# A change to a kernel

A Trainium2 kernel in Tile. Each change is traced through the code before it is run; then its result is given, and at the end why.

## The inputs

From the reference program:

~~~python
kernel_name = 'mk_decoder_preln_d1_seqx_r8_3b52e6'
~~~

The reference program's inputs, by name, type and shape:

~~~text
x: float32 [16, 64, 256]
ctx_512: float32 [16, 64, 64]
L0_attn_wq_codes: float32 [256, 2048]
L0_attn_wq_scales: float32 [8, 2048]
L0_attn_bq: float32 [2048]
L0_attn_wk_codes: float32 [256, 2048]
L0_attn_wk_scales: float32 [8, 2048]
L0_attn_bk: float32 [2048]
L0_attn_wv_codes: float32 [256, 2048]
L0_attn_wv_scales: float32 [8, 2048]
L0_attn_bv: float32 [2048]
L0_attn_wo_codes: float32 [2048, 256]
L0_attn_wo_scales: float32 [64, 256]
L0_attn_bo: float32 [256]
L0_xattn_Wq: float32 [2048, 256]
L0_xattn_w_kc_q: float32 [16, 128, 192]
L0_xattn_w_kc_kv: float32 [16, 128, 64]
L0_xattn_W_qr: float32 [16, 192, 64]
L0_xattn_W_kr: float32 [16, 64, 64]
L0_xattn_Wo: float32 [256, 2048]
L0_ffn_Wg: float32 [16, 256]
L0_ffn_W1: float32 [16, 176, 256]
L0_ffn_W3: float32 [16, 176, 256]
L0_ffn_W2: float32 [16, 256, 176]
L0_ffn_Ws1: float32 [352, 256]
L0_ffn_Ws3: float32 [352, 256]
L0_ffn_Ws2: float32 [256, 352]
~~~

## The kernel

This version passes the check below. Parts that the changes do not touch are left out, as marked.

~~~python
from contextlib import ExitStack, contextmanager
import concourse.bass as bass
import concourse.tile as tile
from concourse import mybir
from concourse.masks import make_identity
from concourse._compat import with_exitstack
F32 = mybir.dt.float32
F32R = mybir.dt.float32r
U32 = mybir.dt.uint32
I32 = mybir.dt.int32
AF = mybir.ActivationFunctionType
ALU = mybir.AluOpType
AX = mybir.AxisListType
B, S, D = 16, 64, 256
NT = B * S
NI = NT // 128
NH, HD = 16, 128
GH = 2
NG = NH // GH
DC, DCQ, R = 64, 192, 64
HQ = DCQ // 2
NQ = NH // 4
E, INTER, NGRP, TOPK, TOPKG = 16, 176, 4, 4, 2
SLOTS = 384
SHI = 2 * INTER
EPS = 1e-5
W_UP = 2 * 3 * 128
W_COLS = W_UP + 2 * D
ROW = D + E
BIG = 1e38
FAR = 65536.0
PIECES = (
# ... lines 33 to 40 left out
BLOCK_HEADS = ((0, 1), (1, 2), (2, 3))
EARLY = {7: 1, 8: 1, 9: 1, 10: 1, 11: 1, 12: 1, 14: 1, 15: 2, 16: 2, 17: 1, 18: 2}
RAW = {"wq": 1024, "wkq": 768, "wqr": 768, "wkr": 256, "wkv": 256, "wot": 1024}
@with_exitstack
def decoder_layer(ctx: ExitStack, tc: tile.TileContext, a: dict, out: bass.AP):
    nc = tc.nc
    PSUM = bass.MemoryType.PSUM
    const = ctx.enter_context(tc.tile_pool(name="const", bufs=1))
    acts = ctx.enter_context(tc.tile_pool(name="acts", bufs=1))
    small = ctx.enter_context(tc.tile_pool(name="small", bufs=3))
    dram = ctx.enter_context(tc.tile_pool(name="dram", bufs=1, space=bass.MemoryType.DRAM))
    ps_mm = ctx.enter_context(tc.tile_pool(name="ps_mm", bufs=4, space=PSUM))
    ps_at = ctx.enter_context(tc.tile_pool(name="ps_at", bufs=2, space=PSUM))
    ps_av = ctx.enter_context(tc.tile_pool(name="ps_av", bufs=2, space=PSUM))
    xw = ctx.enter_context(tc.tile_pool(name="xw", bufs=2))
    def mm_tile(rows=128, cols=512):
        return ps_mm.tile([128, 512], F32, tag="mm", name="mm")[:rows, :cols]
    def at_tile(shape):
        return ps_at.tile(shape, F32, tag="at", name="at")
    def av_tile():
        return ps_av.tile([128, 512], F32, tag="av", name="av")
    @contextmanager
    def after(*instructions):
        with ExitStack() as order:
            for ins in instructions:
                order.enter_context(tc.issue_after(ins))
            yield
    def matmuls(ps, pairs):
        for n, (l, r) in enumerate(pairs):
            m = nc.tensor.matmul(ps, lhsT=l, rhs=r, start=(n == 0), stop=(n == len(pairs) - 1))
        return m.ins
    def three(left, right):
        return [(left[0], right[0]), (left[0], right[1]), (left[1], right[0])]
    def parts_of(src, hi, lo, eng=None):
        nc.scalar.copy(hi, src)
        return (eng or nc.vector).tensor_tensor(lo, src, hi, ALU.subtract).ins
    x_pairs = [acts.tile([128, 2, D], F32, tag=f"x{n}", name=f"x{n}") for n in range(NI // 2)]
    x = [t[:, i, :] for t in x_pairs for i in range(2)]
    for i in range(4):
        (nc.scalar if i % 2 else nc.sync).dma_start(
            out=x[i], in_=a["x"][i * 128 : (i + 1) * 128, :]
        )
# ... lines 83 to 87 left out
    ident = const.tile([128, 128], F32, tag="ident", name="ident")
    make_identity(nc, ident)
    idle = av_tile()
    def turn_idly(times):
        for n in range(times):
            nc.tensor.transpose(idle[:, n % 4 * 128 : n % 4 * 128 + 128], ident, ident)
    turn_idly(22)
    half_power = const.tile([128, 4], F32, tag="half_power", name="half_power")
    nc.gpsimd.memset(half_power, -0.5)
    bqkv = const.tile([128, 3, NH], F32, tag="bqkv", name="bqkv")
    bo = const.tile([128, D], F32, tag="bo", name="bo")
    rope_q = const.tile([128, 3, 4, S], F32, tag="rope_q", name="rope_q")
    rope_k = const.tile([128, 2, DC], F32, tag="rope_k", name="rope_k")
    pts = [const.tile([128, 8, 2, S], F32, tag=f"pt{n}", name=f"pt{n}") for n in range(3)]
    zeros = const.tile([128, D], F32, tag="zeros", name="zeros")
    for t in (*pts, zeros):
        nc.gpsimd.memset(t, 0.0)
    n_pt, pn_turned = [0], []
    def load_constants():
        nc.sync.dma_start(out=bo, in_=a["bo"].partition_broadcast(128))
        nc.sync.dma_start(out=rope_q, in_=a["rope_q"])
        nc.sync.dma_start(out=rope_k, in_=a["rope_k"])
    variances, rstds, shifts, highs, lows = [], [], [], [], []
    norms, scaled, turned, silus, exps, softened = [], [], [], [], [], []
    def layernorm_t(which, halves=(0, 1), rows=None, meanwhile=None):
        xn_t = []
        order = ExitStack()
        for half in halves:
            mv = small.tile([128, 4, 2], F32, tag="ln_mv", name="ln_mv")
            for k in range(4):
                st = small.tile([128, 6], F32, tag="ln_st", name="ln_st")
# ... lines 119 to 122 left out
            var = small.tile([128, 4], F32, tag="ln_var", name="ln_var")
# ... lines 124 to 126 left out
            rstd = small.tile([128, 4], F32, tag="ln_rstd", name="ln_rstd")
            rstds.append(nc.gpsimd.tensor_tensor(rstd, var, half_power, ALU.pow).ins)
            shift = small.tile([128, 4], F32, tag="ln_shift", name="ln_shift")
# ... lines 130 to 138 left out
            for k in range(4):
                t = rows[k] if rows else small.tile([128, D], F32, tag="ln_x", name="ln_x", bufs=4)
# ... lines 141 to 155 left out
            parts = [
                acts.tile([128, 2, 512], F32R, tag=f"xn{half}{n}", name=f"xn{half}{n}_{which}")
# ... lines 158 to 183 left out
    xd = dram.tile([TOPK * NT + (E - 1) * SLOTS, ROW], F32, tag="xd", name="xd")
    yd = dram.tile([(E - 1) * SLOTS + TOPK * NT, D], F32, tag="yd", name="yd")
    def side_by_side(sent, others):
        for other in others:
            tc.declare_no_dep(sent, other, reason="each writes rows of its own")
        others.append(sent)
    def behind(read, writes):
        for w in writes:
            tc.add_manual_dep(
                read,
                w.name,
                mybir.DependencyInfo(mybir.DependencyClass.Sync, mybir.DependencyReason.DATA),
                reason="it reads rows of each",
            )
    def clear_slots(part, parts):
        n_in, n_out = (E - 1) * SLOTS, TOPK * NT
        for rows, first, n, p in ((xd, n_out, n_in, 80), (yd, n_in, n_out, 128)):
# ... lines 201 to 210 left out
        )
    def weight_parts(src, t, w, down_lo):
        nc.sync.dma_start(out=t, in_=src)
        nc.scalar.copy(w[0], t)
        for eng, cols in (
            (nc.vector, slice(0, W_UP)),
            (down_lo, slice(W_UP, W_COLS)),
        ):
            eng.tensor_tensor(w[1][:, cols], t[:, cols], w[0][:, cols], ALU.subtract)
        return w
    def expert_up(w, xs, n):
        ps = [mm_tile(cols=n) for _ in range(3)]
        return ps, [expert_up_part(k, w, xs, t) for k, t in enumerate(ps)][-1]
    def expert_up_part(k, w, xs, ps):
        pairs = []
        for c in range(2):
            cols = slice((c * 3 + k) * 128, (c * 3 + k + 1) * 128)
            pairs += three([p[:, cols] for p in w], [p[:, c, :] for p in xs])
        return matmuls(ps, pairs)
# ... lines 230 to 242 left out
    with ExitStack() as attn:
        soft = attn.enter_context(tc.tile_pool(name="soft", bufs=3))
        raw = attn.enter_context(tc.tile_pool(name="raw", bufs=1))
        xc = attn.enter_context(tc.tile_pool(name="xc", bufs=1))
        def softmax(sc, scale, eng=None):
            shape = [128, 8, S]
            m = small.tile([128, 8], F32, tag="sm_m", name="sm_m")
            nc.vector.tensor_reduce(m, sc, AX.X, ALU.max)
            p = soft.tile(shape, F32, tag="p", name="p")
            s = small.tile([128, 8], F32, tag="sm_s", name="sm_s")
# ... lines 253 to 264 left out
            pn = soft.tile(shape, F32, tag="pn", name="pn")
# ... lines 266 to 270 left out
            return pn
        def transposed(pn):
            ps = at_tile([128, 8, S])
            for n in range(4):
                last = nc.tensor.transpose(
                    ps[:, 2 * n : 2 * n + 2, :].rearrange("p a q -> p (a q)"),
                    pn[:, 2 * n : 2 * n + 2, :].rearrange("p a k -> p (a k)"),
                    ident,
                )
            pn_turned[:] = [last.ins]
            pt = pts[n_pt[0] % len(pts)]
            n_pt[0] += 1
            nc.scalar.copy(pt[:S, :, 0, :], ps[:S])
            pn_turned.append(nc.scalar.copy(pt[S:, :, 1, :], ps[S:]).ins)
            return pt
        kv = xc.tile([128, NI, DC], F32, tag="kv", name="kv")
        kv_bd = xc.tile([128, B, 2, S], F32, tag="kv_bd", name="kv_bd")
        def raw_tile(tag, shape):
            n = shape[1] * shape[2]
            t = raw.tile([128, RAW[tag]], F32, tag=tag, name=tag)
            return t[: shape[0], :n].rearrange("p (a b) -> p a b", a=shape[1])
# ... lines 292 to 299 left out
            def table(k, cols):
                return rope_k[:, k : k + 1, cols].broadcast_to([128, NI, cols.stop - cols.start])
# ... lines 302 to 324 left out
        def quad_steps(qd, weights, pool):
# ... lines 326 to 340 left out
            w_s = pool.tile([128, 3, 2, 2, DC], F32, tag="w_s", name="w_s")
            nc.gpsimd.memset(w_s, 0.0)
            yield
            w_q = [
                pool.tile([128, 2, 2, 4 * HQ], F32R, tag=f"w_q{n}", name=f"w_q{n}")
# ... lines 346 to 385 left out
            w_o = [pool.tile([128, 2, D], F32R, tag=f"w_o{n}", name=f"w_o{n}") for n in range(2)]
# ... lines 387 to 399 left out
        weights, quad_loads = {}, []
        def early_steps():
            yield from context_steps()
            yield from quad_steps(0, weights, xw)
            yield from quad_steps(1, weights, xw)
        early = early_steps()
        with tc.tile_pool(name="sw", bufs=2, side="right") as sw, tc.tile_pool(name="sa", bufs=2, side="right") as sa:
            loads, upto_head, loaded, mults, adds = [], [], {}, {}, []
            def load_weights(gr, names):
                for n in names:
                    k = "qkvo".index(n)
                    code = sw.tile([128, 2, 256], F32, tag="code", name="code", bufs=3)
                    scale = sw.tile([128, 2, 256], F32, tag="scale", name="scale", bufs=3)
                    nc.sync.dma_start(out=code, in_=a["codes"][gr, :, k])
                    load = nc.sync.dma_start(
                        out=scale,
                        in_=a["scales"][gr, :, k].unsqueeze(1).broadcast_to([16, 8, 2, 256]),
                    )
                    loads.append(load.ins)
                    loaded.setdefault(gr, {})[n] = code, scale
            def multiply(gr, names, *order):
                for n in names:
                    w = sw.tile([128, 2, 256], F32R, tag=f"w{n}", name=f"w{n}")
                    eng = nc.vector if n in "qk" or n == "v" and gr == 0 else nc.gpsimd
                    with after(*order):
                        mults[n] = eng.tensor_tensor(w, *loaded[gr].pop(n), ALU.mult).ins
                    ws.setdefault(gr, {})[n] = w
            ws = {}
            def values_of(w):
                v = sa.tile([128, NI, GH * HD], F32, tag="v", name="v")
# ... lines 430 to 442 left out
            def head_qk(w, h, begun=None):
                qk = begun or [sa.tile([128, NT], F32, tag=f"{n}T", name=f"{n}T") for n in "qk"]
                if begun:
                    with after(head_qk_part(w, h, qk, 1, 0, xn_t[0])):
                        for which in range(2):
                            head_qk_part(w, h, qk, which, 1, xn_t[1])
                    return qk
                for which in range(2):
                    for half in range(2):
                        head_qk_part(w, h, qk, which, half, xn_t[half])
                return qk
# ... lines 454 to 487 left out
            def head_values(v, pt, h):
                k0 = (h % GH) * HD
                o = [sa.tile([128, NT], F32R, tag=f"o{n}", name=f"o{n}", bufs=4) for n in range(2)]
# ... lines 491 to 508 left out
            def project(w, os, tiles=range(NI)):
                for i in tiles:
                    ps = mm_tile(cols=D)
                    cols = slice(i * 128, (i + 1) * 128)
                    matmuls(
                        ps,
                        [(os[k][n][:, cols], w["o"][:, k, :]) for k in range(GH) for n in range(2)],
                    )
                    nc.vector.tensor_tensor(x[i], ps, x[i], ALU.add)
            vs, qks, pns, os, drawn, put_off = {}, {}, {}, {}, {}, []
            begun = []
            def first_queries(xn_h):
                with after(turned[-1]):
                    turn_idly(14)
                load_weights(0, "qk")
                multiply(0, "q", variances[1])
                multiply(0, "k", scaled[3], lows[1])
                nc.sync.dma_start(out=bqkv, in_=a["bqkv"])
                load_weights(0, "v")
                begun.extend(sa.tile([128, NT], F32, tag=f"{n}T", name=f"{n}T") for n in "qk")
                return head_qk_part(ws[0], 0, begun, 0, 0, xn_h)
# ... lines 530 to 581 left out
        fs = ctx.enter_context(
            tc.tile_pool(name="fs", bufs=1, side="right", reuse_waits="tile")
        )
        normed = [None, None]
        upto = fs.tile([128, 128], F32, tag="upto", name="upto")
        ones = fs.tile([128, 128], F32, tag="ones", name="ones")
        first_slot = fs.tile([128, 4, E], F32, tag="first_slot", name="first_slot")
        carry = fs.tile([128, 4 * E], F32, tag="carry", name="carry")
        spill = fs.tile([128, TOPK, NI], F32, tag="spill", name="spill")
        wg_p = fs.tile([128, 2, 2, E], F32R, tag="wg_p", name="wg_p")
        ws2_p = [fs.tile([128, 3, D], F32R, tag=f"ws2{n}", name=f"ws2{n}") for n in range(2)]
        ws13_p = []
        logits = [fs.tile([128, 4, E], F32, tag=f"lg{h}", name=f"lg{h}") for h in range(2)]
        over = [fs.tile([128, 4, E], F32, tag=f"over{h}", name=f"over{h}") for h in range(2)]
        selected = [fs.tile([128, 4, E], F32, tag=f"sel{h}", name=f"sel{h}") for h in range(2)]
        places = [fs.tile([128, 4, E], F32, tag=f"nth{h}", name=f"nth{h}") for h in range(2)]
        slots = [fs.tile([128, TOPK, 4], F32, tag=f"slot{h}", name=f"slot{h}") for h in range(2)]
        row_of = fs.tile([128, NI], F32, tag="row_of", name="row_of")
        targets = [fs.tile([128, TOPK, 4], U32, tag=f"to{h}", name=f"to{h}") for h in range(2)]
        before = fs.tile([128, NI + 1, E], F32, tag="before", name="before")
        def load_shared(raw_of):
# ... lines 603 to 615 left out
            for n in range(2):
                t = xw.tile([128, 2, 2, 4 * HQ], F32R, tag=f"w_q{n}", name=f"ws13{n}")
# ... lines 618 to 627 left out
        def token_rows(half):
            return [rows[half][k // 2][:, k % 2, :D] for k in range(4)]
        rows = [None, None]
        sent_rows, sent_for = [], [[] for _ in range(TOPK)]
        def best(vals, n, sel):
            m = sel.shape[2]
            top = fs.tile([128, 4, 8], F32, tag="top", name="top")
            left = fs.tile(list(vals.shape), F32, tag=f"left{m}", name=f"left{m}")
            for k in range(4):
                nc.vector.max(top[:, k, :], vals[:, k, :])
            nc.vector.memset(top[:, :, n:], -3 * BIG)
            for k in range(4):
                nc.vector.match_replace(left[:, k, :], top[:, k, :], vals[:, k, :], 3 * BIG)
            nc.vector.tensor_tensor(sel, left[:, :, :m], vals[:, :, :m], ALU.not_equal)
        def choices(nth, sel):
            ch = fs.tile([128, TOPK, 4, E], F32, tag="ch", name="ch")
            for k in range(TOPK):
                nc.vector.scalar_tensor_tensor(
                    ch[:, k], nth, k + 1.0, sel, ALU.is_equal, ALU.mult
                )
            return ch
        def choose(half):
# ... lines 650 to 665 left out
            groups = fs.tile([128, 4, NGRP + 6], F32, tag="groups", name="groups", bufs=2)
            nc.vector.memset(groups, -3 * BIG)
            nc.vector.tensor_reduce(groups[:, :, :NGRP], by_group, AX.X, ALU.max)
            limit = fs.tile([128, 4, NGRP], F32, tag="limit", name="limit")
            best(groups, TOPKG, limit)
            nc.vector.tensor_scalar(limit, limit, 2 * BIG, -BIG, ALU.mult, ALU.add)
            cand = fs.tile([128, 4, E + 4], F32, tag="cand", name="cand", bufs=2)
# ... lines 673 to 691 left out
            back = fs.tile([128, 4], F32, tag="back", name="back")
# ... lines 693 to 713 left out
            slot = fs.tile([128, 4, E], F32, tag="slot", name="slot")
# ... lines 715 to 718 left out
            of = fs.tile([128, TOPK, 4, E], F32, tag="of", name="of")
# ... lines 720 to 726 left out
        def send(half, choices=range(TOPK), waits=()):
            to = targets[half]
            for k in choices:
                for i in range(4):
                    sent = nc.gpsimd.indirect_dma_start(
                        out=xd[: TOPK * NT + (E - 1 - k) * SLOTS],
                        out_offset=bass.IndirectOffsetOnAxis(ap=to[:, k, i : i + 1], axis=0),
                        in_=rows[half][i // 2][:, i % 2, :],
                        in_offset=None,
                    ).ins
                    side_by_side(sent, sent_rows)
                    sent_for[k].append(sent)
                    behind(sent, waits)
        def slots_are_short():
            ps = av_tile()[:, :E]
            nc.tensor.matmul(ps, lhsT=ones, rhs=before[:, NI, :], start=True, stop=True)
            most = fs.tile([128, 1], F32, tag="most", name="most")
            nc.vector.tensor_reduce(most, ps[:, : E - 1], AX.X, ALU.max)
            short = fs.tile([128, 1], I32, tag="short", name="short")
            nc.vector.tensor_scalar(short, most, SLOTS + 0.5, None, ALU.is_gt)
            return nc.values_load(short[:1], min_val=0, max_val=1)
        def weights_without_slot(half, p):
            w = over[half]
            nc.vector.tensor_tensor(w, w, selected[half], ALU.mult)
            nc.vector.tensor_tensor(w, w, p, ALU.mult)
            return w
        def weights_of_choices(half):
            shape = [128, 4, E]
            lg = logits[half]
            m = fs.tile([128, 4], F32, tag="r_m", name="r_m")
            nc.vector.tensor_reduce(m, lg, AX.X, ALU.max)
            p = fs.tile(shape, F32, tag=f"r_p{half}", name=f"r_p{half}")
            nc.vector.tensor_tensor(p, lg, m.unsqueeze(2).broadcast_to(shape), ALU.subtract)
            exps.append(nc.scalar.activation(p, p, AF.Exp).ins)
            s = fs.tile([128, 4], F32, tag="r_s", name="r_s")
            nc.vector.tensor_reduce(s, p, AX.X, ALU.add)
            nc.vector.reciprocal(s, s)
            nc.vector.tensor_tensor(p, p, s.unsqueeze(2).broadcast_to(shape), ALU.mult)
            sel = selected[half]
            last = fs.tile([128, 4], F32, tag=f"cl{half}", name=f"cl{half}")
            nc.vector.tensor_tensor(last, sel[:, :, E - 1], p[:, :, E - 1], ALU.mult)
            nth = fs.tile(shape, F32, tag="slot", name="nth_back")
            nc.vector.tensor_tensor(
                nth, places[half], sel[:, :, E - 1 :].broadcast_to(shape), ALU.add
            )
            ch = choices(nth, sel)
            kept = fs.tile(shape, F32, tag="slot", name="kept")
            nc.vector.scalar_tensor_tensor(kept, over[half], 0.5, p, ALU.is_lt, ALU.mult)
            nc.vector.tensor_tensor(
                ch, ch, kept.unsqueeze(1).broadcast_to([128, TOPK, 4, E]), ALU.mult
            )
            w = fs.tile([128, TOPK, 4], F32, tag=f"cw{half}", name=f"cw{half}")
            nc.vector.tensor_reduce(w, ch, AX.X, ALU.add)
            return w, last, p
        def shared_up(half, k, pool):
            n = min(128, SHI - k * 128)
            cols = slice(k * 128, k * 128 + n)
            ps = []
            for w in range(2):
                t = mm_tile(rows=n)
                pairs = []
                for c in range(2):
                    pairs += three(
                        [p[:, w, c, cols] for p in ws13_p], [p[:, c, :] for p in normed[half]]
                    )
                matmuls(t, pairs)
                ps.append(t)
            g = pool.tile([128, 512], F32, tag=f"rt{k % 2}0", name="sg")[:n]
            silus.append(nc.scalar.activation(g, ps[0], AF.Silu).ins)
            if half == 0:
                return g, ps[1]
            h = pool.tile([128, 512], F32, tag=f"rt{k % 2}1", name="sh")[:n]
            nc.scalar.copy(h, ps[1])
            return g, h
        def shared_hidden(k, g, up, pool, h_p=None):
            n = min(128, SHI - k * 128)
            h = pool.tile([128, 512], F32, tag=f"rt{k % 2}0", name="sgh")[:n]
            nc.vector.tensor_tensor(h, up, g, ALU.mult)
            h_p = [
                t[:n]
                for t in h_p
                or [
                    pool.tile([128, 512], F32R, tag=f"c_t{m}", name=f"sh{m}", bufs=4)
                    for m in range(2)
                ]
            ]
            lows.append(parts_of(h, h_p[0], h_p[1]))
            return h_p
        def shared_output(half, hs):
            for k in range(4):
                ps = mm_tile(cols=D)
                cols = slice(k * 128, (k + 1) * 128)
                pairs = []
                for t, h_p in enumerate(hs):
                    n = min(128, SHI - t * 128)
                    pairs += three([p[:, cols] for p in h_p], [w[:n, t, :] for w in ws2_p])
                matmuls(ps, pairs)
                i = half * 4 + k
                nc.vector.tensor_tensor(x[i], ps, x[i], ALU.add)
        def add_last(half, k, ps):
            i = half * 4 + k
            nc.vector.scalar_tensor_tensor(
                x[i], ps, routed[half][1][:, k : k + 1], x[i], ALU.mult, ALU.add
            )
        routed = []
        with (
            tc.tile_pool(name="xb", bufs=1, reuse_waits="tile") as xb,
            tc.tile_pool(name="xa", bufs=2, reuse_waits="tile") as xa,
        ):
            def rope_table(t, k):
                return rope_q[:, t, k : k + 1, :].broadcast_to([128, 8, S])
            def rotated_queries(w_q, half, roped):
                for t in range(3):
                    m = []
                    for ab in range(2):
                        ps = mm_tile()
                        cols = slice(t * 128, (t + 1) * 128)
                        pairs = []
                        for c in range(2):
                            pairs += three(
                                [w[:, c, ab, cols] for w in w_q],
                                [p[:, c, :] for p in xn_t[half]],
                            )
                        asked = matmuls(ps, pairs)
                        ps3 = ps.rearrange("p (b s) -> p b s", s=S)
                        for k in range(2):
                            mt = xa.tile(
                                [128, 8, S], F32, tag=f"rt{ab}{k}", name=f"rt{ab}{k}"
                            )
                            factors = nc.vector.tensor_tensor(
                                mt, ps3, rope_table(t, 2 * ab + k), ALU.mult
                            )
                            m.append(mt)
                    for ab, (one, two, op) in enumerate(
                        ((m[0], m[3], ALU.subtract), (m[2], m[1], ALU.add))
                    ):
                        r = xa.tile([128, 512], F32, tag=f"roped{t}{ab}", name=f"roped{t}{ab}", bufs=1)
                        nc.gpsimd.tensor_tensor(
                            r.rearrange("p (b s) -> p b s", s=S), one, two, op
                        )
                        roped.append(r)
                    roped_last[0] = factors.ins
                    yield asked
            def pair_queries(w_s, roped, roped_done=()):
                ps, products = [mm_tile() for _ in range(2)], []
                left = [4 if h in (1, 2) else 2 for h in range(4)]
                first = [True] * 4
                for t in range(3):
                    for ab in range(2):
                        for blk in range(2):
                            h = BLOCK_HEADS[t][blk]
                            left[h] -= 1
                            products.append(
                                nc.tensor.matmul(
                                    ps[h // 2][(h % 2) * 64 : (h % 2) * 64 + 64],
                                    lhsT=w_s[:, t, blk, ab, :],
                                    rhs=roped[2 * t + ab],
                                    start=first[h],
                                    stop=left[h] == 0,
                                ).ins
                            )
                            first[h] = False
                behind(products[0], roped_done)
                q_rs = []
                for pr in range(2):
                    q_r = xa.tile([128, 512], F32, tag="q_r", name="q_r", bufs=2)
                    nc.scalar.copy(q_r, ps[pr])
                    q_rs.append(q_r)
                return q_rs, products[-1]
            def pair_scores(q_r, half, eng):
                sc = at_tile([128, 8, S])
                sc4 = sc.rearrange("p (h g) s -> p h g s", h=2)
                for g in range(2):
                    for pp in range(2):
                        for par in range(2):
                            b = 4 * g + 2 * par + pp
                            last = nc.tensor.matmul(
                                sc4[par * 64 : par * 64 + 64, :, 2 * g + pp, :],
                                lhsT=q_r[:, b * S : (b + 1) * S],
                                rhs=kv_bd[:, half * 8 + b],
                                start=True,
                                stop=True,
                            )
                return softmax(sc, None, eng), last.ins
            def pair_context(pt, half):
                av = av_tile()
                for k in range(4):
                    for hp in range(2):
                        last = nc.tensor.matmul(
                            av[hp * 64 : hp * 64 + 64, k * 128 : (k + 1) * 128],
                            lhsT=kv[:, half * 4 + k, :],
                            rhs=pt[:, 4 * hp + k].rearrange("p a q -> p (a q)"),
                            start=True,
                            stop=True,
                        )
                c_t = [
                    xa.tile([128, 512], F32R, tag=f"c_t{n}", name=f"c_t{n}", bufs=4)
                    for n in range(2)
                ]
                parts_of(av, c_t[0], c_t[1])
                return c_t, last.ins
            def cross_project(w_o, c_ts, half, last):
                for k in range(4):
                    ps = (av_tile()[:, :D] if last else mm_tile(cols=D))
                    cols = slice(k * 128, (k + 1) * 128)
                    pairs = []
                    for pr in range(2):
                        pairs += three(
                            [c[:, cols] for c in c_ts[pr]], [w[:, pr, :] for w in w_o]
                        )
                    m = matmuls(ps, pairs)
                    i = half * 4 + k
                    nc.vector.tensor_tensor(x[i], ps, x[i], ALU.add)
                return m
            def dense_weights():
                parts = [
                    xw.tile([128, 2, 2, 4 * HQ], F32R, tag=f"w_q{n}", name=f"w_last{n}")
                    .rearrange("p a b c -> p (a b c)")[:, :W_COLS]
                    for n in range(2)
                ]
                up = xb.tile([128, 3, 2, 2, DC], F32, tag="w_s", name="w_last_up")
                down = xb.tile([128, 2, D], F32, tag="w_o0", name="w_last_down")
                for t, cols in (
                    (up.rearrange("p a b c d -> p (a b c d)"), slice(0, W_UP)),
                    (down.rearrange("p a b -> p (a b)"), slice(W_UP, W_COLS)),
                ):
                    nc.sync.dma_start(out=t, in_=a["W123"][E - 1][:, cols])
                    parts_of(t, parts[0][:, cols], parts[1][:, cols])
                return parts
            def dense_up(half, *order):
                ps = []
                for k in range(3):
                    ps.append(mm_tile())
                    with after(order[k]):
                        expert_up_part(k, w_last, normed[half], ps[k])
                g, up, g2, up2 = (
                    xa.tile([128, 512], F32, tag=f"roped{t}", name=f"dense{t}", bufs=1)
                    for t in ("00", "01", "20", "21")
                )
                silus.append(nc.scalar.activation(g, ps[0], AF.Silu).ins)
                nc.scalar.copy(up, ps[1])
                silus.append(nc.scalar.activation(g2[64:], ps[2][:64], AF.Silu).ins)
                nc.scalar.copy(up2[64:], ps[2][64:])
                return g, up, g2, up2
            def dense_gated(g, up, g2, up2):
                h_p = [
                    xa.tile([128, 512], F32R, tag=f"roped1{n}", name=f"dense1{n}", bufs=1)
                    for n in range(2)
                ]
                h_p.append(xa.tile([128, 512], F32R, tag="q_r", name="dense2"))
                nc.vector.tensor_tensor(g, up, g, ALU.mult)
                parts_of(g, h_p[0], h_p[1])
                nc.vector.tensor_tensor(g2[:64], up2[64:], g2[64:], ALU.mult)
                parts_of(g2[:64], h_p[2][:64], h_p[2][64:])
                return h_p
            def dense_out(h_p, half, tiles, add):
                for k in tiles:
                    ps = av_tile()[:, :D]
                    expert_output(ps, w_last, h_p, slice(k * 128, k * 128 + 128))
                    add(half, k, ps)
            xn_t = xn_t2
            units = [(0, 0), (1, 0), (0, 1), (2, 0), (3, 0), (1, 1), (2, 1), (3, 1)]
            late = {1: quad_steps(2, weights, xb), 3: quad_steps(3, weights, xw)}
            prep = iter(())
            roped, pns = {}, {}
            roped_last, projected = [None], None
            for n in range(len(units) + 2):
                here = range(len(units))
                if n in late:
                    prep = late[n]
                    next(prep)
                roped[n] = []
                qd, half = units[min(n, len(units) - 1)]
                rotate = iter(rotated_queries(weights[qd][0], half, roped[n]) if n in here else ())
                with after(*([projected] if n < len(units) and projected else [])):
                    pts_n = [transposed(pn) for pn in pns.pop(n - 2, ())]
                if n < len(units):
                    roped_done = list(roped_last)
                    order = [m for m in [next(rotate, None)] if m]
                    if n - 1 in here:
                        with after(*order, *([pn_turned[0]] if n > 2 else [])):
                            q_rs, product = pair_queries(
                                weights[units[n - 1][0]][1], roped.pop(n - 1), roped_done
                            )
                        order = [product]
                    c_ts = []
                    for pt in pts_n:
                        with after(*order):
                            c_t, product = pair_context(pt, units[n - 2][1])
                        order = [product]
                        c_ts.append(c_t)
                    if n == 0:
                        with tc.issue_after(highs[-1]), tc.issue_after(lows[-1]):
                            xn_t += layernorm_t(2, (1,))
                    else:
                        pns[n - 1] = []
                        for q_r in q_rs:
                            with after(*order):
                                pn, product = pair_scores(q_r, units[n - 1][1], nc.gpsimd)
                            order = [product]
                            pns[n - 1].append(pn)
                    if n in late:
                        with after(*order):
                            next(prep)
                    with after(*order):
                        next(rotate)
                    if n in late:
                        next(prep)
                else:
                    if n - 1 in here:
                        q_rs, _ = pair_queries(weights[units[n - 1][0]][1], roped.pop(n - 1))
                    c_ts = [pair_context(pt, units[n - 2][1])[0] for pt in pts_n]
                    if n - 1 in here:
                        pns[n - 1] = [pair_scores(q_rs[0], units[n - 1][1], nc.vector)[0]]
                    if n - 1 in here:
                        pns[n - 1].append(pair_scores(q_rs[1], units[n - 1][1], nc.vector)[0])
                if n - 2 in here:
                    projected = cross_project(
                        weights[units[n - 2][0]][2], c_ts, units[n - 2][1], n - 1 == len(units)
                    )
                for _ in rotate:
                    pass
                if n == 3:
                    next(prep)
                else:
                    for _ in prep:
                        pass
                if n < 4:
                    with after(quad_loads[(1, 2, 2, 3)[n]]):
                        for part in range(2):
                            clear_slots(2 * n + part, 8)
                if n == 5:
                    load_shared(
                        lambda k: raw_tile(*(
                            ("wq", [128, 2, SHI]),
                            ("wkq", [128, 2, SHI]),
                            ("wqr", [128, 2, D]),
                            ("wot", [128, 2, D]),
# ... lines 1065 to 1067 left out
                if n == 6:
                    rows[0] = [raw_tile(tag, [128, 2, ROW]) for tag in ("wq", "wkq")]
                    normed[0] = layernorm_t(3, (0,), token_rows(0))[0]
                if n == 7:
                    choose(0)
                    send(0, (0, 1))
                if n == 8:
                    w_last = dense_weights()
                    with after(exps[-1]):
                        routed.append(weights_of_choices(0))
                if n == 9:
                    rows[1] = [
                        xw.tile([128, 3, 2, 2, DC], F32, tag="w_s", name="rows1")
# ... lines 1081 to 1083 left out
                    ]
                    normed[1] = layernorm_t(3, (1,), token_rows(1))[0]
                    high = highs[-1]
                    scored, placed, aimed = choose(1)
                    sh = [
                        xb.tile([128, 2, 2, 4 * HQ], F32R, tag=f"w_q{m}", name=f"sh{m}")
# ... lines 1090 to 1093 left out
                    for k in range(3):
                        with after(*pn_turned[(0 if k else 1) :]):
                            up = shared_up(0, k, xa)
                            part = [t[:, k * 512 : (k + 1) * 512] for t in sh]
                            hs.append(shared_hidden(k, *up, xa, part))
                    with tc.issue_after(rstds[-1]):
                        send(0, (2,), [lows[-1]])
                    with after(projected, scaled[-1]):
                        shared_output(0, hs)
                    send(0, (3,), [high])
                    send(1)
                    with after(high):
                        dense_ups = dense_up(0, turned[-1], scored, scored)
                    with after(aimed, scored):
                        ups = [shared_up(1, 0, xa)]
                    with after(aimed, placed):
                        ups.append(shared_up(1, 1, xa))
                        hs = [shared_hidden(k, *ups[k], xa) for k in range(2)]
                        ups.append(shared_up(1, 2, xa))
                        hs.append(shared_hidden(2, *ups[2], xa))
                        h_p = dense_gated(*dense_ups)
                        shared_output(1, hs)
                        dense_out(h_p, 0, range(4), add_last)
    fw = ctx.enter_context(tc.tile_pool(name="fw", bufs=2, reuse_waits="tile"))
    fx = ctx.enter_context(tc.tile_pool(name="fx", bufs=2, reuse_waits="tile"))
    fh = ctx.enter_context(tc.tile_pool(name="fh", bufs=2, reuse_waits="tile"))
    fy = ctx.enter_context(tc.tile_pool(name="fy", bufs=2, reuse_waits="tile"))
    gated, up_done = [None], [None]
    def expert_weights(src, down_lo=nc.gpsimd):
        return weight_parts(
            src,
            fw.tile([128, W_COLS], F32, tag="w123", name="w123"),
            [
                fw.tile([128, W_COLS], F32R, tag=f"w123{n}", name=f"w123{n}", bufs=3)
                for n in range(2)
            ],
            down_lo,
        )
    def expert_inputs(e):
        t = fx.tile([128, SLOTS // 128, ROW], F32, tag="xr", name="xr", bufs=3)
# ... lines 1134 to 1139 left out
        to = fx.tile([128, SLOTS // 128], U32, tag="to", name="to", bufs=8)
        parts = [fx.tile([128, 2, SLOTS], F32R, tag=f"xs{n}", name=f"xs{n}") for n in range(2)]
# ... lines 1142 to 1151 left out
    def expert_hidden(w, xs, n):
        ps, up_done[0] = expert_up(w, xs, n)
        g, h, g2, h2 = (
            fh.tile([128, SLOTS], F32, tag=tag, name=tag)[:, :n] for tag in ("g", "h", "g2", "h2")
        )
        h_p = [
            fh.tile([128, SLOTS], F32R, tag=tag, name=tag)[:, :n] for tag in ("hp0", "hp1", "hp2")
# ... lines 1159 to 1166 left out
    def send_outputs(e, w, h_p, to):
        last = []
        y = fy.tile([128, SLOTS // 128, D], F32, tag="y", name="y")
        ps = [av_tile() for _ in range(2)]
# ... lines 1171 to 1188 left out
    def load_outputs(k):
        tiles = []
        for n in range(NI // 2):
            t = fy.tile([128, 2, D], F32, tag="got", name="got", bufs=9)
            first = (E - 1) * SLOTS + (TOPK - 1 - k) * NT + n * 256
            got = nc.sync.dma_start(
                out=t, in_=yd[first : first + 256].rearrange("(p i) d -> p i d", p=128)
            ).ins
            behind(got, returned)
            tiles.append(t)
        return tiles
    def add_outputs(k, got, cw):
        for i in range(NI):
            y, w = got[i // 2][:, i % 2], cw[i // 4][:, k, i % 4 : i % 4 + 1]
            if i % 3 == 2:
                nc.scalar.activation(y, y, AF.Copy, scale=w)
                nc.gpsimd.tensor_tensor(x[i], x[i], y, ALU.add)
            else:
                nc.vector.scalar_tensor_tensor(x[i], y, w, x[i], ALU.mult, ALU.add)
    def dense_hidden(w, half, n):
        return expert_hidden(w, [p[:, :, n * 256 : n * 256 + 256] for p in normed[half]], 256)
    def dense_output(w, h_p, half, n, add):
        for b in range(2):
            ps = av_tile()[:, :D]
            expert_output(ps, w, h_p, slice(b * 128, b * 128 + 128))
            add(half, 2 * n + b, ps)
    def dense_expert(w, half, add):
        for n in range(2):
            dense_output(w, dense_hidden(w, half, n), half, n, add)
# ... lines 1218 to 1248 left out
        for ins in (*last, gated[0]):
# ... lines 1250 to 1261 left out
    def add_over(half, k, ps):
        i = half * 4 + k
        nc.vector.scalar_tensor_tensor(
            x[i], ps, w_over[half][:, k, :1], x[i], ALU.mult, ALU.add
        )
    with tc.If(short > 0):
        w_over = [weights_without_slot(half, routed[half][2]) for half in range(2)]
        with tc.For_i(0, E - 1, 1) as e:
            w = expert_weights(a["W123"][bass.ds(e, 1)].rearrange("o p c -> p (o c)"))
            for half in range(2):
                dense_expert(w, half, add_over)
                t = fs.tile([128, 4, E], F32, tag="slot", name="w_next")
# ... lines 1274 to 1277 left out
def _rope(length, dim):
    import numpy as np
    inv = np.float32(1.0) / np.float32(10000.0) ** (
        np.arange(0, dim, 2, dtype=np.float32) / np.float32(dim)
    )
    f = np.arange(length, dtype=np.float32)[:, None] * inv[None, :].astype(np.float32)
    return (np.repeat(g(f).astype(np.float32), 2, axis=-1) for g in (np.sin, np.cos))
# ... lines 1285 to 1288 left out
    up = out[:, :, : W_UP].reshape(E, 128, 2, 3, 128)
# ... lines 1290 to 1299 left out
def kernel(**inputs):
# ... lines 1301 to 1304 left out
    sa, xa, ff = "L0_attn_", "L0_xattn_", "L0_ffn_"
    arrays = {"x": v["x"].reshape(NT, D), "ctx": v["ctx_512"].reshape(NT, DC)}
    for part, rows in (("codes", 128), ("scales", 4)):
# ... lines 1308 to 1318 left out
    def quads(w):
        return w.reshape(NQ, NH // NQ, HD, -1).transpose(0, 2, 1, 3)
# ... lines 1321 to 1337 left out
    arrays["rope_k"] = np.tile(np.stack([cos, sin], axis=1), (2, 1, 1))
# ... lines 1339 to 1341 left out
    arrays["first_slot"] = np.tile(np.append(first, -FAR), 4).astype(np.float32)
    arrays["carry"] = np.tile(np.arange(E) > 0, 4).astype(np.float32)
    pairs = np.arange(NT).reshape(NI // 2, 128, 2).transpose(1, 0, 2).reshape(128, NI)
    arrays["row_of"] = ((E - 1) * SLOTS + TOPK * NT + pairs).astype(np.float32)
    arrays["empty"] = np.tile(
# ... lines 1347 to 1353 left out
    for name, arr in arrays.items():
        arr = np.ascontiguousarray(arr)
        feed[f"in_{name}"] = arr
        aps[name] = nc.dram_tensor(
            f"in_{name}", arr.shape, mybir.dt.from_np(arr.dtype), kind="ExternalInput"
        ).ap()
    out = nc.dram_tensor("out_0", (NT, D), F32, kind="ExternalOutput").ap()
# ... lines 1361 to 1365 left out
~~~

## The check

Each version is built for the chip and then run in the instruction-level simulator with its race detector on. The run must end, and the outputs must be finite and agree with the reference within bounds. A version can fail by a data race, a semaphore race, a deadlock, NaN or inf, wrong values, a read of memory that it has not written, or a refusal by the build. The simulator fills memory that was never written with NaN and refuses most reads of bytes that still belong to an earlier tile. Tile gives a tile its slot at its first write; tiles of one tag take their slots in the order in which the code first writes them, while other ready work may be reordered; a deadlock over slots is found when the kernel is built.

## Change 1, to the kernel above

~~~diff
--- before.py
+++ after.py
@@ -72,8 +72,9 @@
     def three(left, right):
         return [(left[0], right[0]), (left[0], right[1]), (left[1], right[0])]
     def parts_of(src, hi, lo, eng=None):
-        nc.scalar.copy(hi, src)
+        high_last[0] = nc.scalar.copy(hi, src).ins
         return (eng or nc.vector).tensor_tensor(lo, src, hi, ALU.subtract).ins
+    high_last = [None]
     x_pairs = [acts.tile([128, 2, D], F32, tag=f"x{n}", name=f"x{n}") for n in range(NI // 2)]
     x = [t[:, i, :] for t in x_pairs for i in range(2)]
     for i in range(4):
@@ -778,19 +779,17 @@
             w = fs.tile([128, TOPK, 4], F32, tag=f"cw{half}", name=f"cw{half}")
             nc.vector.tensor_reduce(w, ch, AX.X, ALU.add)
             return w, last, p
-        def shared_up(half, k, pool):
+        def shared_products(half, k, w):
             n = min(128, SHI - k * 128)
             cols = slice(k * 128, k * 128 + n)
-            ps = []
-            for w in range(2):
-                t = mm_tile(rows=n)
-                pairs = []
-                for c in range(2):
-                    pairs += three(
-                        [p[:, w, c, cols] for p in ws13_p], [p[:, c, :] for p in normed[half]]
-                    )
-                matmuls(t, pairs)
-                ps.append(t)
+            t = mm_tile(rows=n)
+            pairs = []
+            for c in range(2):
+                pairs += three([p[:, w, c, cols] for p in ws13_p], [p[:, c, :] for p in normed[half]])
+            return t, matmuls(t, pairs)
+        def shared_up(half, k, pool, ps=None):
+            n = min(128, SHI - k * 128)
+            ps = ps or [shared_products(half, k, w)[0] for w in range(2)]
             g = pool.tile([128, 512], F32, tag=f"rt{k % 2}0", name="sg")[:n]
             silus.append(nc.scalar.activation(g, ps[0], AF.Silu).ins)
             if half == 0:
@@ -951,8 +950,9 @@
                     (down.rearrange("p a b -> p (a b)"), slice(W_UP, W_COLS)),
                 ):
                     nc.sync.dma_start(out=t, in_=a["W123"][E - 1][:, cols])
-                    parts_of(t, parts[0][:, cols], parts[1][:, cols])
-                return parts
+                    if cols.start == 0:
+                        parts_of(t, parts[0][:, cols], parts[1][:, cols])
+                return parts, lambda: parts_of(t, parts[0][:, cols], parts[1][:, cols])
             def dense_up(half, *order):
                 ps = []
                 for k in range(3):
@@ -998,52 +998,73 @@
                 roped[n] = []
                 qd, half = units[min(n, len(units) - 1)]
                 rotate = iter(rotated_queries(weights[qd][0], half, roped[n]) if n in here else ())
-                with after(*([projected] if n < len(units) and projected else [])):
-                    pts_n = [transposed(pn) for pn in pns.pop(n - 2, ())]
-                if n < len(units):
-                    roped_done = list(roped_last)
-                    order = [m for m in [next(rotate, None)] if m]
-                    if n - 1 in here:
-                        with after(*order, *([pn_turned[0]] if n > 2 else [])):
-                            q_rs, product = pair_queries(
-                                weights[units[n - 1][0]][1], roped.pop(n - 1), roped_done
-                            )
+                if n == len(units) + 1:
+                    half, ups, c_ts, order = units[-1][1], [], [], []
+                    for pn in pns.pop(n - 2):
+                        with after(*order):
+                            pt = transposed(pn)
+                        with after(pn_turned[0]):
+                            ps, product = shared_products(0, 0, len(ups))
+                        ups.append(ps)
+                        with after(product):
+                            c_t, product = pair_context(pt, half)
+                        c_ts.append(c_t)
                         order = [product]
-                    c_ts = []
-                    for pt in pts_n:
+                    c_high = high_last[0]
+                    with after(product):
+                        ps, product = shared_products(0, 1, 0)
+                    ups.append(ps)
+                    with after(product):
+                        projected = cross_project(weights[units[-1][0]][2], c_ts, half, True)
+                    with after(c_high):
+                        rest_of_last()
+                else:
+                    with after(*([projected] if n < len(units) and projected else [])):
+                        pts_n = [transposed(pn) for pn in pns.pop(n - 2, ())]
+                    if n < len(units):
+                        roped_done = list(roped_last)
+                        order = [m for m in [next(rotate, None)] if m]
+                        if n - 1 in here:
+                            with after(*order, *([pn_turned[0]] if n > 2 else [])):
+                                q_rs, product = pair_queries(
+                                    weights[units[n - 1][0]][1], roped.pop(n - 1), roped_done
+                                )
+                            order = [product]
+                        c_ts = []
+                        for pt in pts_n:
+                            with after(*order):
+                                c_t, product = pair_context(pt, units[n - 2][1])
+                            order = [product]
+                            c_ts.append(c_t)
+                        if n == 0:
+                            with tc.issue_after(highs[-1]), tc.issue_after(lows[-1]):
+                                xn_t += layernorm_t(2, (1,))
+                        else:
+                            pns[n - 1] = []
+                            for q_r in q_rs:
+                                with after(*order):
+                                    pn, product = pair_scores(q_r, units[n - 1][1], nc.gpsimd)
+                                order = [product]
+                                pns[n - 1].append(pn)
+                        if n in late:
+                            with after(*order):
+                                next(prep)
                         with after(*order):
-                            c_t, product = pair_context(pt, units[n - 2][1])
-                        order = [product]
-                        c_ts.append(c_t)
-                    if n == 0:
-                        with tc.issue_after(highs[-1]), tc.issue_after(lows[-1]):
-                            xn_t += layernorm_t(2, (1,))
+                            next(rotate)
+                        if n in late:
+                            next(prep)
                     else:
-                        pns[n - 1] = []
-                        for q_r in q_rs:
-                            with after(*order):
-                                pn, product = pair_scores(q_r, units[n - 1][1], nc.gpsimd)
-                            order = [product]
-                            pns[n - 1].append(pn)
-                    if n in late:
-                        with after(*order):
-                            next(prep)
-                    with after(*order):
-                        next(rotate)
-                    if n in late:
-                        next(prep)
-                else:
-                    if n - 1 in here:
-                        q_rs, _ = pair_queries(weights[units[n - 1][0]][1], roped.pop(n - 1))
-                    c_ts = [pair_context(pt, units[n - 2][1])[0] for pt in pts_n]
-                    if n - 1 in here:
-                        pns[n - 1] = [pair_scores(q_rs[0], units[n - 1][1], nc.vector)[0]]
-                    if n - 1 in here:
-                        pns[n - 1].append(pair_scores(q_rs[1], units[n - 1][1], nc.vector)[0])
-                if n - 2 in here:
-                    projected = cross_project(
-                        weights[units[n - 2][0]][2], c_ts, units[n - 2][1], n - 1 == len(units)
-                    )
+                        if n - 1 in here:
+                            q_rs, _ = pair_queries(weights[units[n - 1][0]][1], roped.pop(n - 1))
+                        c_ts = [pair_context(pt, units[n - 2][1])[0] for pt in pts_n]
+                        if n - 1 in here:
+                            pns[n - 1] = [pair_scores(q_rs[0], units[n - 1][1], nc.vector)[0]]
+                        if n - 1 in here:
+                            pns[n - 1].append(pair_scores(q_rs[1], units[n - 1][1], nc.vector)[0])
+                    if n - 2 in here:
+                        projected = cross_project(
+                            weights[units[n - 2][0]][2], c_ts, units[n - 2][1], n - 1 == len(units)
+                        )
                 for _ in rotate:
                     pass
                 if n == 3:
@@ -1072,7 +1093,7 @@
                     choose(0)
                     send(0, (0, 1))
                 if n == 8:
-                    w_last = dense_weights()
+                    w_last, rest_of_last = dense_weights()
                     with after(exps[-1]):
                         routed.append(weights_of_choices(0))
                 if n == 9:
@@ -1092,8 +1113,11 @@
                     ]
                     hs = []
                     for k in range(3):
-                        with after(*pn_turned[(0 if k else 1) :]):
-                            up = shared_up(0, k, xa)
+                        while len(ups) < 2 * k + 2:
+                            with after(projected):
+                                ups.append(shared_products(0, k, len(ups) % 2)[0])
+                        with after(c_high):
+                            up = shared_up(0, k, xa, ups[2 * k : 2 * k + 2])
                             part = [t[:, k * 512 : (k + 1) * 512] for t in sh]
                             hs.append(shared_hidden(k, *up, xa, part))
                     with tc.issue_after(rstds[-1]):
~~~

### Trace

1. The diff, in its order.
- `parts_of` stores its scalar copy in `high_last[0]`; operands unchanged.
- `shared_up` is split: `shared_products(half, k, w)` writes one `mm` PSUM tile and returns it with its last matmul; `shared_up` takes an optional `ps`.
- `dense_weights` splits only the up columns at once and returns a lambda for the down columns (tag `w_o0`, parts in tags `w_q0`, `w_q1`).
- The trip `n == 9` gets its own branch: transposes (`at`), three shared products (`mm`), two contexts (`av`), `cross_project`, then `rest_of_last()`. The old code is indented beneath `else`.
- `n == 8` unpacks a pair.
- The `k` loop takes `ups[2 * k : 2 * k + 2]` and orders scalar work behind `c_high`.

2. `high_last`. It is assigned after the `def` but before `x_pairs`, so before every call. `c_high = high_last[0]` is taken right after the two-trip loop. The latest `parts_of` call is then the second `pair_context`, whose copy writes `c_t[0]` on ScalarE. The vector subtract reads `src` in PSUM and `hi` in SBUF, so it has one PSUM tensor input, which is within the limit of one that the Trainium skill's page "PSUM — Partial Sum Buffer" gives. Same operands as before; closed.

3. Trip `n = 9` indices. `len(units) = 8`, so `n == len(units) + 1` holds only for 9. `units[-1] = (3, 1)` equals the old `units[n - 2] = units[7]`, giving `half = 1` and `weights[3][2]`. `pns.pop(7)`: trip 8 has `n - 1 = 7 in here`, and its `else` branch stores one list entry and appends another, so two entries exist. The old call to `cross_project` had `n - 1 == len(units)`, true; the new one passes `True`. `rotate` is `iter(())`. No context is lost.

4. Which product lands where? First `pn`: `len(ups) = 0`, so `(0, 0, 0)`. Second: `(0, 0, 1)`. Then `(0, 1, 0)`. In the `k` loop:
- `k = 0` needs 2 and has 3, so it adds nothing; slice `[0:2]` is w 0 and w 1.
- `k = 1` needs 4: `len = 3`, `3 % 2 = 1`, so `(0, 1, 1)`; slice `[2:4]`.
- `k = 2` needs 6: `4 % 2 = 0`, then `5 % 2 = 1`, slice `[4:6]`.
Rows: `n = min(128, 352 - k*128)` = 128, 128, 96, computed alike in both functions. The pairing matches the Silu gate in `ps[0]` and the factor in `ps[1]`.

5. Are the product operands written that early? `normed[0]` is set at `n == 6`. `ws13_p` is filled by `load_shared`, called at `n == 5`; its body is partly left out, but both calls precede trip 9 in the code. The `w_q` slots of `xw` (2): quads 0, 1, 3, then ws13, then w_last. ws13 would replace quad 1, whose last rotation is unit 5, at trip 5 before `load_shared`; w_last replaces quad 3, whose last rotation is trip 7. Nothing takes a slot between w_last and the products, and ws13 is still held, since the products read it. Closed by allocation order.

6. PSUM slots: could the longer-held `mm` tiles deadlock? `ps_mm` has 4 slots. After `cross_project` three are held: (0,0,0), (0,0,1), (0,1,0). Between them and their readers the code has `layernorm_t(3, (1,))` and `choose(1)`, whose PSUM pools are left out. Suppose both use `mm`. One slot remains, and its tiles are drained by their own readers. For a cycle, the drain of the three would have to depend on the normalisation. The drain of (0,0,0) is `activation(g, ps[0], AF.Silu)`, writing `rt00` in `xa`; its earlier owners are rotation products already consumed. Its only added order is `after(c_high)`. The drain of (0,0,1) is the multiply in `shared_hidden`, into the second `rt00` slot. The drain of (0,1,0) is a Silu into `rt10`. None reads `x`, `normed[1]` or routing data, so the scheduler can issue them while a later tile waits. No cycle in the printed lines.

7. Same question for the remaining `mm` tiles: (0,1,1), (0,2,0), (0,2,1) come under `after(projected)`. `projected` is the last matmul of `cross_project`, which uses `av` tiles, so it takes no `mm` slot itself. `k = 2` reuses `rt00`: the `sg` and `sgh` of `k = 0` are freed by the multiply and by `parts_of` into `sh`. That chain matches the old order of writes within each tag.

8. TensorE edges in trip 9: transpose 1, products (0,0,0), context 1, transpose 2, products (0,0,1), context 2, products (0,1,0), cross. Each edge points backwards in the trace. Context 1 needs `pt` from scalar copies, which, of this trip's TensorE work, need only transpose 1. Cross needs `c_ts` and `av` slots: two slots, drained by the two `parts_of`. `at` has two slots, released by softmax reads of trip 8, whose results the transposes need anyway. Slots for the first three `mm` tiles come from trip 8's `pair_queries` and `cross_project`, drained by `q_r` copies and x adds. Acyclic.

9. Accumulation bits: each tile `[128, 512]` F32 is 2048 bytes, one bank. The Trainium skill's page "PSUM — Partial Sum Buffer" says a `first_mm` clears its own bank only, so no held product is touched. Correct for 96 rows also, as the tile owns its bank.

10. The deferred lambda. Does late binding pick wrong columns? After the loop `t` is the `down` view and `cols` is `slice(W_UP, W_COLS)`; both are locals of `dense_weights`, so the outer code cannot rebind them. The first pass has `cols.start == 0` and splits the up part; the second has 768 and is left to the lambda. `rest_of_last()` runs once, at trip 9, before `dense_up` and `dense_out` are traced, so `expert_output` finds columns 768 to 1279 written. `w_o0` has one slot in `xb`; no printed line between trip 8 and the lambda takes that tag. Its scalar copy sits behind `c_high`, already traced.

11. Dropped orders. The old edge from transposes to the former `projected`, and the edges to `pn_turned` on the shared work, were scheduling hints. Data on those paths is held by tile reads and writes: `pts` is a rotation of three fixed tiles, whose write-after-read is tracked by access. `sh` parts are written after `xb`'s quad 2 owners are released. The gather DMAs still use `lows[-1]`, the value that `shared_hidden` appends, and `high`.

12. `shared_up(1, ...)` passes no `ps`, so the comprehension makes w 0 and w 1 as before. The rebinding of `ups` at `[shared_up(1, 0, xa)]` comes after the last use of the old list.

13. Weighing: no fault found. The riskiest new access is the set of three `mm` tiles held across `layernorm_t` and `choose(1)`; it is closed by the drain through `activation(g, ps[0], AF.Silu)`, ordered only behind `c_high`. What remains open is the left-out bodies of those two functions. The forecast is a pass.

Verdict before the run: it passes the check (chance of passing: 86 in 100).

### Result

The version passed the check. It also gave the right result on a Trainium2 chip.

## Why change 1 passed

A near version read memory that it had not written, or went out of bounds:

~~~text
RuntimeError: Attempt to read data for sbuf tensor w_last0_4732 (id: 662) accessed memory that's potentially conflicting with
  - w_q0_3402 (line 346, id: 473)
~~~

From that version to this one:

~~~diff
--- before.py
+++ after.py
@@ -951,5 +951,5 @@
                 ):
                     nc.sync.dma_start(out=t, in_=a["W123"][E - 1][:, cols])
-                    if t is up:
+                    if cols.start == 0:
                         parts_of(t, parts[0][:, cols], parts[1][:, cols])
                 return parts, lambda: parts_of(t, parts[0][:, cols], parts[1][:, cols])
~~~

The easiest place to break is the split of `dense_weights`. Its parts sit in tags `w_q0` and `w_q1` of `xw`, slots that held a quad's weights before, so every column of `w_last` must be written before it is read: columns 0 to 767 before `expert_up_part`, the rest before `expert_output`. `if cols.start == 0:` is true on the first pass, where `cols` is `slice(0, W_UP)`, and columns 0 to 767 are split at once. On return `t` and `cols` are those of the second pass, so the lambda splits columns 768 to 1279. `rest_of_last()` calls it in trip 9, before `dense_out` is traced.

The near version tests `t is up`. The tuple holds `up.rearrange(...)`, a view and not the object `up`, so by the printed code the test is false on both passes. The lambda still covers only the down columns, and columns 0 to 767 are never written. The message says a read of `w_last0` meets bytes of `w_q0`, the earlier tile of that tag. It names no reading instruction; `expert_up_part` in `dense_up` is the likely one.

The deciding rule, a refused read of bytes that still belong to an earlier tile, is in the check's description and the message. The chip run of this version, with the right result, is reported separately.

The trace in hindsight. The forecast was right. Step 10 decided it: it ran both passes by hand and covered columns 0 to 767 and 768 to 1279. Step 13 ranked the held `mm` tiles as riskiest, while the near version's run failed on the columns of step 10.

Step 11 is false in "The old edge from transposes to the former `projected`": that edge had the condition `n < len(units)`, so at n = 9 it did not exist, and for n below 8 it remains in the `else` branch. Only the `pn_turned` edges on the shared work were dropped. Step 11 also calls the DMAs of `send` gathers: they carry `out_offset` and write rows of `xd`, so they are scatters.

Steps 5 and 6 leaned on left-out bodies of `load_shared`, `layernorm_t` and `choose`; the pass settles for the build and simulator that no slot deadlock or unwritten read arises there.

To carry over. When a loop that fills a tile piece by piece is split between an immediate part and a deferred closure, check for each pass which condition is true and which loop values the closure keeps, so that every column is written before its first read; a view made by `rearrange` should not be expected to be the object it came from.
